# A change to a kernel

A Trainium2 kernel in raw Bass for eight cores. Each change is traced through the code before it is run; then its result is given, and at the end why.

## The inputs

From the reference program:

~~~python
kernel_name = 'mk_decoder_postln_d2_seqx_r8_bf7d46'
~~~

The reference program's inputs, by name, type and shape, before any split over the cores:

~~~text
x: float32 [32, 128, 128]
ctx_1024: float32 [32, 128, 128]
fside_BxSx4_0: float32 [32, 128, 4]
L0_attn_Wq: float32 [128, 128]
L0_attn_bq: float32 [128]
L0_attn_Wk: float32 [32, 128]
L0_attn_bk: float32 [32]
L0_attn_Wv: float32 [32, 128]
L0_attn_bv: float32 [32]
L0_attn_Wo: float32 [128, 128]
L0_attn_bo: float32 [128]
L0_xattn_Wq: float32 [128, 1024]
L0_xattn_Wk: float32 [128, 1024]
L0_xattn_Wv: float32 [128, 1024]
L0_xattn_Wo: float32 [1024, 128]
L0_ffn_switch_w: float32 [128, 8]
L0_ffn_switch_b: float32 [8]
L0_ffn_w1: float32 [8, 128, 512]
L0_ffn_b1: float32 [8, 512]
L0_ffn_w2: float32 [8, 512, 128]
L0_ffn_b2: float32 [8, 128]
L1_attn_w_qkv: float32 [3072, 128]
L1_attn_w_out: float32 [128, 1024]
L1_attn_b_out: float32 [128]
L1_xattn_Wq: float32 [1024, 128]
L1_xattn_bq: float32 [1024]
L1_xattn_Wk: float32 [1024, 128]
L1_xattn_bk: float32 [1024]
L1_xattn_Wv: float32 [1024, 128]
L1_xattn_bv: float32 [1024]
L1_xattn_Wo: float32 [128, 1024]
L1_xattn_bo: float32 [128]
L1_xattn_Wg: float32 [16, 8]
L1_xattn_bg: float32 [16]
L1_ffn_router_w: float32 [128, 8]
L1_ffn_router_b: float32 [8]
L1_ffn_w1: float32 [8, 128, 512]
L1_ffn_b1: float32 [8, 512]
L1_ffn_w2: float32 [8, 512, 128]
L1_ffn_b2: float32 [8, 128]
~~~

## The kernel

This version passes the check below. Parts that the changes do not touch are left out, as marked.

~~~python
from contextlib import ExitStack
import numpy as np
import concourse.bass as bass
from concourse import mybir
F32 = mybir.dt.float32
BF16 = mybir.dt.bfloat16
F32R = mybir.dt.float32r
ALU = mybir.AluOpType
ACT = mybir.ActivationFunctionType
AX = mybir.AxisListType
NCORES = 8
NB = 32 // NCORES
S = 128
D = 128
H = 16
G = 4
HG = H // G
# ... lines 18 to 24 left out
CLIP = 1e-6
# ... lines 26 to 59 left out
class Core:
    def __init__(self, nc, stack, dram):
# ... lines 62 to 66 left out
        self.bank = [stack.enter_context(nc.psum_tensor(f"bank{i}", [128, 512], F32)) for i in range(8)]
# ... lines 68 to 92 left out
        self.shifted_mem = self.sb("shifted_mem", [128, 2, HG * S])
        self.probs_mem = self.sb("probs_mem", [128, G, HG * S])
        self.probsT_mem = self.sb("probsT_mem", [128, HG, S])
# ... lines 96 to 104 left out
    def sb(self, name, shape, dt=F32, stack=None):
        return (stack or self.stack).enter_context(self.nc.sbuf_tensor(name, shape, dt))
# ... lines 107 to 116 left out
def value_weights(core, layer, old_read=()):
    def scalar(act):
        def quarter(k, g):
            if g == 2 * (1 - layer):
# ... lines 121 to 123 left out
                act.activation(core.wv_high[:, :], core.lev_w[2], ACT.Copy).then_inc(core.s_wvh, 1)
# ... lines 125 to 146 left out
class Geometry:
# ... lines 148 to 152 left out
    def __init__(self, core, emb, scratch):
# ... lines 154 to 162 left out
        self.boxes = part(BOXES)
# ... lines 164 to 180 left out
    def load(self, sp):
        sp.dma_start(self.boxes, self.dram["boxes_wide"]).then_inc(self.s_in, 16)
# ... lines 183 to 187 left out
    def pair(self, t, q):
        return t[:, q * self.W:(q + 1) * self.W]
    def by_pairs(self, t, q, r0, r1):
        return self.pair(t, q)[r0:r1].rearrange("p (n m) -> p n m", n=self.NJ)
    def grid(self, t, q, r0, r1):
        return t[r0:r1, q * S:(q + 1) * S].rearrange("p (a n) -> p a n", a=1).broadcast_to([r1 - r0, self.NJ, S])
    def columns(self, t, q, r0, r1):
        return t[r0:r1, q * self.NJ:(q + 1) * self.NJ].rearrange("p (n a) -> p n a", a=1)\
            .broadcast_to([r1 - r0, self.NJ, S])
    def gpsimd(self, pool):
        K, pos = self.K, self.pos
        def prepare():
# ... lines 200 to 204 left out
            pool.tensor_scalar(self.size, self.size, 1.0, 1.0, ALU.mult, ALU.add)
            pool.tensor_scalar(self.size_j, self.size_j, 1.0, 1.0, ALU.mult, ALU.add).then_inc(self.s_pre, 1)
# ... lines 207 to 209 left out
            pool.tensor_scalar(lo[0:K], lo[0:K], 0.5, 0.0, ALU.mult, ALU.add)
            pool.tensor_scalar(lo_j[0:K], lo_j[0:K], 0.5, 0.0, ALU.mult, ALU.add).then_inc(self.s_pre, 1)
        def distance(q):
# ... lines 213 to 218 left out
            pool.tensor_tensor(t, t, self.grid(self.size, q, 0, K), ALU.mult).then_inc(self.s_dist, 1)
        def angle(q, part):
            t, m, off, n = self.pair(pos, q), self.pair(self.turns, q), self.pair(self.off, q), 7 * q
            if part == 0:
                pool.wait_ge(self.s_log, 2)
                pool.wait_ge(self.s_diff, q + 1)
                pool.tensor_scalar(t, t, 100.0, 0.0, ALU.mult, ALU.add).then_inc(self.s_ang, 1)
                pool.wait_ge(self.s_ang, n + 1)
                pool.tensor_scalar(m, t, float(1 / (2 * np.pi)), MAGIC, ALU.mult, ALU.add).then_inc(self.s_ang, 1)
                pool.wait_ge(self.s_ang, n + 2)
                pool.tensor_scalar(m, m, 1.0, -MAGIC, ALU.mult, ALU.add).then_inc(self.s_ang, 1)
            else:
                for step, turn in enumerate((TWO_PI_HI, TWO_PI_LO)):
                    pool.wait_ge(self.s_ang, n + 3 + 2 * step)
                    pool.tensor_scalar(off, m, -turn, 0.0, ALU.mult, ALU.add).then_inc(self.s_ang, 1)
# ... lines 234 to 245 left out
    def vector(self, v):
        K, pos = self.K, self.pos
        def floor(q):
            t = self.pair(pos, q)[0:K]
            v.wait_ge(self.s_dist, 2 * q + 2)
            v.scalar_tensor_tensor(out=t, in0=t, scalar=-1.0, in1=t, op0=ALU.mult, op1=ALU.max)\
# ... lines 252 to 258 left out
        def bound(q):
            t = self.pair(pos, q)
# ... lines 261 to 263 left out
            v.scalar_tensor_tensor(out=self.pair(self.cosines, q), in0=t, scalar=-1.0, in1=t, op0=ALU.mult,
# ... lines 265 to 277 left out
    def scalar(self, act):
        K = self.K
        def logs():
# ... lines 281 to 285 left out
            act.preload_act_table(ACT.Exp)
        def quarter(k, g):
# ... lines 288 to 292 left out
            elif (k, g) == COSINE_AT:
                act.activation(self.cosines, self.cosines, ACT.Sin, bias=self.quarter_turn[:, :], scale=-1.0)\
# ... lines 295 to 297 left out
class Tail:
    def __init__(self, core, st, name, bank, bias=None, router=None, x_ready=None, b0=0, done=0):
        self.core, self.bank, self.bias, self.router, self.x_ready = core, bank, bias, router, x_ready
        self.b0, self.done = b0, done
        self.steps = 3 + (bias is not None)
        sb = lambda n, shape: core.sb(f"{name}{b0}_{n}", shape, stack=st)
# ... lines 304 to 323 left out
    def residual(self, v, b):
# ... lines 325 to 332 left out
        if self.bias is not None:
            v.tensor_tensor(self.res[:, :], self.res[:, :], self.bias, ALU.add).then_inc(self.res_step, 1)
# ... lines 335 to 345 left out
    def normalise(self, v, b):
        v.wait_ge(self.rstd_ready, b + 1)
        v.tensor_scalar(self.tokens(self.core.x_all, b), self.res[:, :], self.mv[:, 0:1], self.rstd[:, 0:1],
                        ALU.subtract, ALU.mult).then_inc(self.xn_ready, 1)
# ... lines 350 to 352 left out
    def move_xT(self, act, b, bank):
        act.wait_ge(self.x_turned, b + 1)
        act.activation(self.tokens(self.core.xT_all, b), bank, ACT.Copy).then_inc(self.x_moved, 1)
# ... lines 356 to 365 left out
        pe.wait_ge(self.x_moved, b + 1)
        pe.wait_ge(self.logits_moved, b + 1)
class Phase:
    def __init__(self, tensor=None, scalar=None, vector=None, gpsimd=None):
        self.tensor, self.scalar, self.vector, self.gpsimd = tensor, scalar, vector, gpsimd
def rope_phase(core, st, scratch):
    dram = core.dram
    HD, VW = 8, 32
    sb = lambda n, shape: core.sb(f"rope_{n}", shape, stack=st)
    sem = lambda n: core.sem(f"rope_{n}")
# ... lines 376 to 382 stand in the diff
    top = sb("top", [128, 2, HG])
    ctx = sb("ctx", [128, 2, H, HD])
    ctxT = sb("ctxT", [128, S])
    first = sb("first", [128, 2 * 192 + 2 * HD])
    wqkv, bqkv = first[:, 0:192], first[:, 192:384]
    cos, sin = first[:, 384:384 + HD], first[:, 384 + HD:384 + 2 * HD]
    out_w = sb("out_w", [128, 2 * D])
    wo, bias = out_w[:, 0:D], out_w[:, D:2 * D]
    z = sb("z", [128, 192])
# ... lines 392 to 395 left out
    raw = sb("raw", [128, HG, S])
# ... lines 397 to 399 left out
    s_prj = [sem("projected0"), sem("projected1")]
    s_mov = [sem("moved0"), sem("moved1")]
# ... lines 402 to 404 left out
    s_scores = sem("scores_ready")
    s_top = sem("top_ready")
    s_exp = sem("exp_ready")
    s_turn = sem("probs_turned")
# ... lines 409 to 417 left out
    tail = Tail(core, st, "rope", bank_t, bias[:, :], None, lambda b: (core.s_x, 16 * X_LOADS))
    core.take_banks(0, bank0=(s_exp, G * NB), bank1=(s_exp, G * NB), bank2=(s_pT, G * NB), bank3=(s_raw, NB),
                    bank4=(s_mov[0], 2 * NB), bank5=(s_mov[1], NB), bank6=(s_cTm, NB), bank7=(tail.x_moved, NB))
# ... lines 421 to 428 left out
    def tensor(pe):
        def project(b, part):
            if part == 0:
                if b > 0:
                    pe.wait_ge(s_mov[0], 2 * b)
                pe.matmul(bank_j[0][:, 0:192], core.xT_all[:, b * S:(b + 1) * S], wqkv[:, :],
                          start=True, stop=True).then_inc(s_prj[0], 1)
            if part == 2:
                pe.wait_ge(s_pad, b + 1)
                if b > 0:
                    pe.wait_ge(s_mov[1], b)
                for r in range(4):
                    mm = pe.transpose(bank_j[1][:, r * S:(r + 1) * S],
                                      qpad[:, 4 * r:4 * r + 4, :].rearrange("p h d -> p (h d)"), core.ident[:, :])
                mm.then_inc(s_prj[1], 1)
# ... lines 444 to 460 stand in the diff
                mm = pe.transpose(bank_p[:, g * S:(g + 1) * S], probs[:, i, g, :], core.ident[:, :])
            mm.then_inc(s_turn, 1)
        def weigh_values(b):
            pe.wait_ge(s_pT, HG * (b + 1))
            if b > 0:
                pe.wait_ge(s_raw, b)
            pe.wait_ge(s_val, b + 1)
            for g in range(G):
                mm = pe.matmul(bank_o[32 * g:32 * g + 32, :], val[:, b % 2, g, :],
                               probsT[:, g, :, :].rearrange("p i n -> p (i n)"), start=True, stop=True)
            mm.then_inc(s_ctx, 1)
        def turn_back(b):
# ... lines 473 to 475 left out
            for i in range(HG):
# ... lines 477 to 490 left out
        def warm(n):
            zero = kT[:, 1, :, :].rearrange("p g n -> p (g n)").bitcast(BF16)
            for _ in range(n):
                pe.matmul(bank_o[:, :], zero[:, 0:128], zero[:, 0:512], start=True, stop=True)
        def quarter(k, g):
            if k == -1:
                if g == 0:
                    pe.wait_ge(s_ones, 1)
                    warm(5)
                    pe.wait_ge(s_w, 16 * FIRST_LOADS)
                    pe.wait_ge(s_ones, 4)
                project(0, g)
                if g in (0, 2):
                    warm(5)
# ... lines 505 to 512 stand in the diff
                turn_context(k - 2)
            if g == 2 and 0 <= k - 1 < NB:
                weigh_values(k - 1)
            if g == 1 and 2 <= k < NB + 2:
                project_out(k - 2)
            if g >= 2 and k < NB:
                turn_probs(k, g - 2)
            elif g < 2 and 0 <= k - 1 < NB:
                turn_probs(k - 1, g + 2)
# ... lines 522 to 526 left out
    def vector(v):
        def rotate(b):
            v.wait_ge(s_prj[0], 2 * b + 1)
            if b > 0:
                v.wait_ge(s_val, b)
            v.tensor_tensor(z[:, :], bank_j[0][:, 0:192], bqkv[:, :], ALU.add).then_inc(s_mov[0], 1)
            v.wait_ge(s_mov[0], 2 * b + 1)
            z3 = z[:, 0:160].rearrange("p (h d) -> p h d", d=HD)
            zc3 = zc[:, :].rearrange("p (h d) -> p h d", d=HD)
            zs3 = zs[:, :].rearrange("p (h d) -> p h d", d=HD)
            def wide(t, a, e):
                return t[:, a:e].rearrange("p (a d) -> p a d", a=1).broadcast_to([128, 20, e - a])
            v.tensor_tensor(zc3, z3, wide(cos, 0, 8), ALU.mult)
            v.tensor_tensor(zs3[:, :, 0:4], z3[:, :, 1:8:2], wide(sin, 0, 4), ALU.mult)
            v.tensor_tensor(zs3[:, :, 4:8], z3[:, :, 0:8:2], wide(sin, 4, 8), ALU.mult).then_inc(s_rope, 1)
            v.wait_ge(s_rope, b + 1)
            def by_group(t3):
                return t3.rearrange("p (g i) d -> p g i d", g=G)
            v.tensor_tensor(qpad[:, :, 0:8].rearrange("p (i g) d -> p g i d", g=G),
                            by_group(zc3[:, 0:16, :]), by_group(zs3[:, 0:16, :]), ALU.add)
            v.tensor_tensor(kpad[:, :, 0:8], zc3[:, 16:20, :], zs3[:, 16:20, :], ALU.add).then_inc(s_pad, 1)
# ... lines 548 to 563 stand in the diff
            i4 = inv_all[:, :].rearrange("p (g i a) -> p g i a", g=G, a=1)
            v.wait_ge(s_back, b + 1)
            v.reciprocal(i4, o4[:, :, :, HD:HD + 1]).then_inc(s_inv, 1)
            v.wait_ge(s_inv, b + 1)
            v.tensor_tensor(ctx[:, b % 2, :, :].rearrange("p (g i) d -> p g i d", g=G),
                            o4[:, :, :, 0:HD], i4.broadcast_to([128, G, HG, HD]), ALU.mult).then_inc(s_norm, 1)
        def quarter(k, g):
# ... lines 571 to 576 stand in the diff
                    v.memset(kpad[:, :, :], 0.0).then_inc(s_ones, 1)
                    v.wait_ge(s_ones, 4)
                    v.wait_ge(s_w, 16 * FIRST_LOADS)
                    v.wait_ge(core.started, 1)
                empty(0, g)
# ... lines 582 to 589 stand in the diff
                tail.normalise(v, k - 2)
            if k + 1 < NB:
                empty(k + 1, g)
            if g == 3 and 0 <= k - 1 < NB:
                scale_context(k - 1)
        return quarter
# ... lines 596 to 606 stand in the diff
        def move_probs(b, i):
            act.wait_ge(s_turn, HG * b + i + 1)
            if b > 0:
                act.wait_ge(s_ctx, b)
            act.activation(probsT[:, :, i, :], bank_p[:, :].rearrange("p (g n) -> p g n", g=G), ACT.Copy)\
                .then_inc(s_pT, 1)
        def exponentials(b, g):
# ... lines 614 to 623 stand in the diff
            act.activation(ctxT[:, :], bank_b[:, 0:S], ACT.Copy).then_inc(s_cTm, 1)
        def move_raw(b):
            act.wait_ge(s_ctx, b + 1)
            if b > 0:
                act.wait_ge(s_back, b)
            act.activation(raw[:, :, :].rearrange("p i n -> p (i n)"), bank_o[:, :], ACT.Copy).then_inc(s_raw, 1)
        def quarter(k, g):
            if k == -1:
                if g == 0:
                    act.wait_ge(core.started, 1)
                    act.preload_act_table(ACT.Exp)
# ... lines 635 to 660 left out
def cross_phase(core, st, layer, x_before, xT_before, router, emb=None, scratch=None,
                fold_after=None, rest_free=None):
    dram = core.dram
    boxes = layer == 1
    w = "x1" if boxes else "x0"
    B0, BEND = NB * layer, NB * (layer + 1)
    HD, CH, VW, FILLS = 64, 8, 65, 3
    sb = lambda n, shape, dt=F32: core.sb(f"cross{layer}_{n}", shape, dt, stack=st)
    sem = lambda n: core.sem(f"cross_{n}")
    bank_s, bank_p, bank_t = core.bank[0:2], core.bank[2], core.bank[6]
    bank_o = core.bank[7 if boxes else 3]
    bank_g = [core.bank[5], core.bank[3]]
    qT = core.qT_mem[:, :, 0:CH * S].rearrange("p a (c n) -> p a c n", c=CH)
    kT = core.kT_mem[:, :, 0:CH * S].rearrange("p a (c n) -> p a c n", c=CH)
    val = core.val_mem[:, :, 0:H * VW].rearrange("p a (h d) -> p a h d", h=H)
    shifted = core.shifted_mem[:, :, :].rearrange("p a (h n) -> p a h n", h=HG)
    probs = core.probs_mem[:, :, :].rearrange("p g (h n) -> p g h n", h=HG)
# ... lines 678 to 681 left out
    top = sb("top", [128, 2, HG])
    inv = sb("inv", [128, HG])
# ... lines 684 to 686 left out
    s_prj = [sem("projected0"), sem("projected1")]
    s_mov = [sem("moved0"), sem("moved1")]
    s_scores = sem("scores_ready")
    s_top = sem("top_ready")
    s_shift = sem("shifted")
    s_exp = sem("exp_ready")
    s_turn = sem("probs_turned")
# ... lines 694 to 700 left out
    bias = None
    if boxes:
        KB = 96
        bias = sb("out_bias", [128, D])
# ... lines 705 to 721 left out
        wl += [(bq[:, :], dram["x1_bq"]), (bk[:, :], dram["x1_bk"]), (bv[:, :], dram["x1_bv"]),
               (bias[:, :], broadcast_rows(dram["x1_bo"], 128)),
               (wbox[:, :, :].rearrange("p h j -> p (h j)"), dram["x1_wbox_sel"]),
               (bg_rest[:, :], broadcast_rows(dram["x1_bg"], KB))]
    tail = Tail(core, st, "cross", bank_t, bias[:, :] if boxes else None, (rw[:, :], rb[:, :]), x_before, B0,
                3 * B0)
    before = core.take_banks(
        1 + 3 * layer, bank0=(s_shift, G * BEND), bank1=(s_shift, G * BEND), bank2=(s_pT, G * BEND),
        bank4=(s_mov[1 if boxes else 0], FILLS * BEND), bank6=(tail.logits_moved, BEND),
        **(dict(bank7=(s_norm, G * BEND), bank5=(s_gated, G * NB), bank3=(s_gated, G * NB)) if boxes
           else dict(bank3=(s_norm, G * BEND), bank5=(s_mov[1], FILLS * BEND))))
    def bank_j(b, k):
        return core.bank[5 if k == 1 and (not boxes or b == B0) else 4]
    def head(g, i):
        return 8 * (g // 2) + 2 * i + g % 2
# ... lines 737 to 739 left out
    def load_weights(sp):
        if layer > 0:
            for k in range(2):
                sp.wait_ge(s_prj[k], FILLS * B0)
            sp.wait_ge(tail.out_ready, B0)
        for t, n in zip(core.att_w, "qk" if boxes else "qkv"):
# ... lines 746 to 752 left out
    def load_feats(sp, b):
        par = b % 2
        if b >= 2:
            sp.wait_ge(s_box, 2 * (b - 1))
        for trig in range(2):
            for kind in range(2):
                p, r = 64 * trig + 32 * kind, 64 * kind + 32 * par
                sp.dma_start(feats[p:p + 32, par, :, :].rearrange("p a n -> p (a n)"),
                             emb[b // 2, trig, r:r + 32, :]).then_inc(s_feats[par], 16)
    def tensor(pe):
        def fill(k, b, n):
            if boxes and b > B0 and k == 1:
                pe.wait_ge(s_mov[0], FILLS * b + n + 1)
            elif boxes and b > B0 and (b, n) != (B0 + 1, 0):
                pe.wait_ge(s_mov[1], FILLS * b + n)
            elif b > 0 or n > 0:
                pe.wait_ge(s_mov[k], FILLS * b + n)
        def project(b, part, banks):
# ... lines 771 to 775 left out
            for k in banks:
                fill(k, b, part)
                if part < 2:
                    wt = (wq, wk)[part]
                    source = (core.xT_all, core.cT_all)[part][:, c0:c0 + S]
                    for cc in range(4):
                        c = 4 * k + cc
                        mm = pe.matmul(bank_j(b, k)[:, cc * S:(cc + 1) * S], wt[:, c * 128:(c + 1) * 128], source,
                                       start=True, stop=True)
                elif boxes:
                    pe.wait_ge(s_cl, 1)
                    pe.wait_ge(core.s_wvl, 2)
                    mm = three_products(pe, bank_j(b, k)[:, :], [t[:, c0:c0 + S] for t in c_parts],
                                        [t[:, k * 512:(k + 1) * 512] for t in (core.wv_high, core.wv_low)])
                else:
                    mm = pe.matmul(bank_j(b, k)[:, :], core.cT_all[:, c0:c0 + S], wv[:, k * 512:(k + 1) * 512],
                                   start=True, stop=True)
                mm.then_inc(s_prj[k], 1)
        def scores(b, g):
            t, par = G * b + g, b % 2
# ... lines 796 to 808 stand in the diff
                pe.wait_ge(s_feats[par], 64 * (lb // 2 + 1))
                if lb == 0:
                    pe.wait_ge(s_mov[1], FILLS * (b + 1))
            if lb > 0 or g > 0:
                pe.wait_ge(s_gated, G * lb + g)
            h0 = 8 * (g // 2)
            for X in range(2):
                pe.matmul(bank_g[X][:, :], ones[:, :], bg_wide[:, h0:h0 + 8, :].rearrange("p h n -> p (h n)"),
                          start=True, stop=False, skip_group_check=True)
                for j in range(4):
                    out = bank_g[X][:, :].rearrange("p (h n) -> p h n", h=8)
                    mm = pe.matmul(out[:, :, 16 * j:16 * j + 16], feats[:, par, 4 * X + j, :],
                                   wbox[:, h0:h0 + 8, :], start=False, stop=(j == 3), skip_group_check=True)
            mm.then_inc(s_box, 1)
        def turn_probs(b, g):
            t = G * b + g
            if boxes:
                pe.wait_ge(s_gated, t - G * B0 + 1)
            else:
                pe.wait_ge(s_exp, t + 1)
            if t > 0:
                pe.wait_ge(s_pT, t)
            for i in range(HG):
                mm = pe.transpose(bank_p[:, i * S:(i + 1) * S], probs[:, g, i, :], core.ident[:, :])
            mm.then_inc(s_turn, 1)
        def weigh_values(b, g):
# ... lines 835 to 838 left out
            if g == 0:
                for k in range(2):
                    pe.wait_ge(s_mov[k], FILLS * (b + 1))
            for i in range(HG):
                mm = pe.matmul(bank_o[:, i * VW:(i + 1) * VW], probsT[:, i, :], val[:, b % 2, head(g, i), :],
# ... lines 844 to 876 left out
        def quarter(k, g):
            b = B0 + k
            now, last, older = 0 <= k < NB, 0 <= k - 1 < NB, k >= 2
# ... lines 880 to 885 left out
            if k == -1:
                if g == 0:
                    pe.wait_ge(s_w, 16 * len(wl))
                    pe.wait_ge(core.s_ctx, 16)
                    pe.wait_ge(core.att_loaded, 112 if boxes else 64)
                    if boxes:
# ... lines 892 to 895 left out
            if k == NB + 1:
                if g == 0:
                    turn_context(b - 2, 1)
                elif g == 1:
                    project_out(b - 2)
                elif g == 2:
                    turn_x(b - 2)
                else:
                    tail.route(pe, b - 2)
# ... lines 905 to 913 stand in the diff
            if k + 1 < NB and boxes and g > 0:
                project(b + 1, g - 1, (1,))
            if g == 0 and older and now:
                project_out(b - 2)
            if g == 3 and now:
                weigh_values(b, 0)
            elif g < 3 and last:
                weigh_values(b - 1, g + 1)
            if g == 3 and older:
                tail.route(pe, b - 2)
            if g >= 2 and now:
# ... lines 925 to 927 left out
            if g == 0 and older and not now:
                project_out(b - 2)
            if k + 1 < NB:
                project(b + 1, g, (0,) if boxes else (0, 1))
# ... lines 932 to 940 left out
    def vector(v):
        def empty(b, part):
            if part == 3:
                return
            par = b % 2
            v.wait_ge(s_prj[1], FILLS * b + part + 1)
            if part == 2:
                v.tensor_copy(val[:, par, 8:16, 0:HD], bank_j(b, 1)[:, :].rearrange("p (h d) -> p h d", d=HD))\
                    .then_inc(s_mov[1], 1)
                return
            dst = (qT, kT)[part][:, par, 4:8, :]
            if boxes:
                bb = (bq, bk)[part][:, 4:8].rearrange("p (c a) -> p c a", a=1).broadcast_to([128, 4, S])
                v.tensor_tensor(dst, bank_j(b, 1)[:, :].rearrange("p (c n) -> p c n", c=4), bb, ALU.add)\
                    .then_inc(s_mov[1], 1)
            else:
                v.tensor_copy(dst.rearrange("p c n -> p (c n)"), bank_j(b, 1)[:, :]).then_inc(s_mov[1], 1)
        def gate(b, g):
            lb = b - B0
            v.wait_ge(s_exp, G * b + g + 1)
            if g % 2 == 0:
                v.wait_ge(s_box, 2 * lb + g // 2 + 1)
            for X in range(2):
                p = probs[:, g, :, 64 * X:64 * X + 64]
                box = bank_g[X][:, :].rearrange("p (h n) -> p h n", h=8)[:, g % 2:8:2, :]
                ins = v.scalar_tensor_tensor(out=p, in0=box, scalar=CLIP, in1=p, op0=ALU.max, op1=ALU.mult)
            ins.then_inc(s_gated, 1)
        def shift(b, g):
            t = G * b + g
            sc = bank_s[g % 2][:, :].rearrange("p (h n) -> p h n", h=HG)
            v.wait_ge(s_scores, t + 1)
            v.tensor_reduce(top[:, g % 2, :], sc, AX.X, ALU.max).then_inc(s_top, 1)
            v.wait_ge(s_top, t + 1)
            if t >= 2:
                v.wait_ge(s_exp, t - 1)
            v.tensor_tensor(shifted[:, g % 2, :, :], sc, top[:, g % 2, :].rearrange("p (h a) -> p h a", a=1)
                            .broadcast_to([128, HG, S]), ALU.subtract).then_inc(s_shift, 1)
        def scale_context(b, g):
            t = G * b + g
            o3 = bank_o[:, 0:HG * VW].rearrange("p (h d) -> p h d", d=VW)
            v.wait_ge(s_ctx, t + 1)
            v.reciprocal(inv[:, :].rearrange("p (h a) -> p h a", a=1), o3[:, :, HD:VW]).then_inc(s_inv, 1)
            v.wait_ge(s_inv, t + 1)
            h0 = head(g, 0)
            v.tensor_tensor(ctx[:, b % 2, h0:h0 + 7:2, :], o3[:, :, 0:HD],
                            inv[:, :].rearrange("p (h a) -> p h a", a=1).broadcast_to([128, HG, HD]), ALU.mult)\
                .then_inc(s_norm, 1)
        def split_box_bias():
# ... lines 989 to 1001 left out
            for part in range(3):
                r = 32 * part
                v.tensor_copy(bg_wide[r:r + 1, :, :], bg_part[r:r + 1, part, :].rearrange("p (h n) -> p h n", n=1)
                              .broadcast_to([1, H, 64])).then_inc(s_bg, 1)
        def quarter(k, g):
            b = B0 + k
            now, last, older = 0 <= k < NB, 0 <= k - 1 < NB, k >= 2
# ... lines 1009 to 1012 left out
            if k == -2:
                if g == 1:
                    v.tensor_copy(bv_wide[:, :, :], bv[:, :].rearrange("p (c a) -> p c a", a=1)
                                  .broadcast_to([128, CH, 128])).then_inc(s_bias, 1)
                elif g == 3:
                    v.wait_ge(s_bias, 2)
                    v.tensor_tensor(bias[:, :], bias[:, :], bank_t[:, 3 * D:4 * D], ALU.add).then_inc(s_bias, 1)
                return
            if k <= 0 and g == 0:
                v.memset(val[:, (b + 1) % 2, :, HD:VW], 1.0)
            if k == -1:
                if g == 0:
                    v.wait_ge(s_w, 16 * len(wl))
                if not boxes:
# ... lines 1027 to 1036 left out
            if now:
# ... lines 1038 to 1040 left out
            if k + 1 < NB and boxes and g > 0:
# ... lines 1042 to 1046 left out
            if g == 3 and now:
# ... lines 1048 to 1050 left out
            if boxes and now:
                gate(b, g)
            if k + 1 < NB and not boxes:
                empty(b + 1, g)
        return quarter
    def scalar(act):
        def empty(b, part, k=0):
            if part == 3:
                return
            par = b % 2
            act.wait_ge(s_prj[k], FILLS * b + part + 1)
            if part == 2:
                act.activation(val[:, par, 8 * k:8 * k + 8, 0:HD],
                               bank_j(b, k)[:, :].rearrange("p (h d) -> p h d", d=HD), ACT.Copy)\
                    .then_inc(s_mov[k], 1)
                return
            dst = (qT, kT)[part]
            if not boxes:
                act.activation(dst[:, par, 0:4, :].rearrange("p c n -> p (c n)"), bank_j(b, k)[:, :], ACT.Copy)\
                    .then_inc(s_mov[k], 1)
                return
            for c in range(4):
                ins = act.activation(dst[:, par, 4 * k + c, :], bank_j(b, k)[:, c * S:(c + 1) * S], ACT.Identity,
                                     bias=(bq, bk)[part][:, 4 * k + c:4 * k + c + 1])
            ins.then_inc(s_mov[k], 1)
        def move_probs(b, g):
            act.wait_ge(s_turn, G * b + g + 1)
            if G * b + g > 0:
                act.wait_ge(s_ctx, G * b + g)
            act.activation(probsT[:, :, :].rearrange("p h n -> p (h n)"), bank_p[:, :], ACT.Copy)\
                .then_inc(s_pT, 1)
        def exponentials(b, g):
            t = G * b + g
            act.wait_ge(s_shift, t + 1)
            if t >= G:
                act.wait_ge(s_turn, t - 3)
            act.activation(probs[:, g, :, :].rearrange("p h n -> p (h n)"),
                           shifted[:, g % 2, :, :].rearrange("p h n -> p (h n)"), ACT.Exp,
                           scale=float(HD) ** -0.5).then_inc(s_exp, 1)
        def move_context(b, half):
# ... lines 1091 to 1093 left out
            act.activation(ctxT[:, 4 * half:4 * half + 4, :].rearrange("p c n -> p (c n)"), bank_t[:, :],
                           ACT.Copy).then_inc(s_cTm, 1)
        def quarter(k, g):
            b = B0 + k
            now, last, older = 0 <= k < NB, 0 <= k - 1 < NB, k >= 2
            if k <= -2:
                if (k, g) == (-3, 2):
                    act.wait_ge(*rest_free)
                    act.activation(c_parts[0][:, :], core.cT_all[:, :], ACT.Copy).then_inc(s_ch, 1)
                return
            if k == -1:
# ... lines 1105 to 1107 left out
                if boxes:
# ... lines 1109 to 1116 left out
            if now and boxes:
                exponentials(b, g)
            if g >= 2 and now:
# ... lines 1120 to 1122 left out
            if now and not boxes:
# ... lines 1124 to 1145 left out
    phase.projected = [(s, FILLS * BEND) for s in s_prj]
    return phase
class Experts:
# ... lines 1149 to 1151 left out
        sb, sem = core.sb, lambda n: core.sem("experts_" + n)
# ... lines 1153 to 1205 left out
    def load_w1(self, sp, layer, pair):
        n = E // 2 * layer + pair
        if n >= 2:
            sp.wait_ge(self.s_w1l, n - 1)
        sp.dma_start(self.w1[:, n % 2, :].rearrange("p (e f) -> p e f", e=2),
                     self.core.dram[f"f{layer}_w1"][2 * pair:2 * pair + 2].rearrange("e p f -> p e f"))\
# ... lines 1212 to 1219 left out
    def split(self, layer):
        def scalar(act):
            def quarter(k, g):
                n = E // 2 * layer + k
                if g == 1:
# ... lines 1225 to 1227 left out
                    act.activation(self.w1h[:, k, :], self.w1[:, n % 2, :], ACT.Copy).then_inc(self.s_w1h, 1)
# ... lines 1229 to 1238 left out
    def layer(self, layer, tail, tail_batches):
# ... lines 1240 to 1244 left out
        before = core.take_banks(2 + 3 * layer, bank0=(self.s_a, FC * STEPS * (layer + 1)),
                                 bank1=(self.s_a, FC * STEPS * (layer + 1)),
                                 **{f"bank{n}": (self.s_acc, STEPS * (layer + 1)) for n in at_y})
# ... lines 1248 to 1259 left out
        def tensor(pe):
            def hidden(tile, e, i):
# ... lines 1262 to 1265 left out
                for half in range(2):
                    if i > 0:
                        pe.wait_ge(self.s_a, FC * (i - 1) + 2 * half + 2)
                    for c in (2 * half, 2 * half + 1):
                        cs = slice((e % 2) * F + c * 128, (e % 2) * F + (c + 1) * 128)
# ... lines 1271 to 1300 left out
        def scalar(act):
            def high(tile):
                act.wait_ge(tail.x_moved, tail_batches + HB * (tile % HALVES + 1))
                act.activation(self.xh[:, tile % 2, :], tokens(core.xT_all, tile), ACT.Copy).then_inc(self.s_xh, 1)
            def exponentials(tile):
                act.wait_ge(self.s_gate, gate_steps(tile) + self.GATE_EXP[layer])
                if top2:
                    act.activation(self.m_e[:, :], self.m_d[:, :], ACT.Exp).then_inc(self.s_gexp, 1)
                else:
                    act.activation(self.t_b[:, :, :], self.t_c[:, :, :], ACT.Exp).then_inc(self.s_gexp, 1)
            def quarter(k, g):
# ... lines 1312 to 1324 left out
                for c in range(FC):
                    act.wait_ge(self.s_h, 2 * i + c // 2 + 1)
                    act.activation(self.hid[:, i % 2, c, :], hidden_chunk(c), func,
                                   bias=self.b1[:, layer, e, c:c + 1]).then_inc(self.s_a, 1)
                if e == E - 1 and not top2:
                    act.preload_act_table(ACT.Exp)
            return quarter
        def vector(v):
# ... lines 1333 to 1336 left out
            def choose(tile, part):
# ... lines 1338 to 1345 left out
                rank = self.order[:, :].rearrange("p (a e) -> p a e", a=1).broadcast_to([128, HB, E])
                def step(ins):
                    nonlocal n
                    n += 1
                    ins.then_inc(self.s_gate, 1)
                def did(ins):
                    step(ins)
                    v.wait_ge(self.s_gate, n)
                def wide(t):
                    return t[:, :].rearrange("p (b a) -> p b a", a=1).broadcast_to([128, HB, E])
                def first_of_largest(source, top, pick):
                    did(v.tensor_tensor(pick, source, wide(top), ALU.is_equal))
                    did(v.tensor_tensor(t_a[:, :, :], pick, rank, ALU.mult))
                    did(v.tensor_reduce(m_b[:, :], t_a[:, :, :], AX.X, ALU.max))
                    did(v.tensor_tensor(pick, t_a[:, :, :], wide(m_b), ALU.is_equal))
                if part == 0:
# ... lines 1362 to 1366 left out
                    if top2:
                        did(v.scalar_tensor_tensor(out=t_b[:, :, :], in0=gates, scalar=NEG, in1=lg, op0=ALU.mult,
# ... lines 1369 to 1371 left out
                elif not top2:
# ... lines 1373 to 1375 left out
                    did(v.tensor_tensor(gates, gates, wide(m_c), ALU.mult))
                else:
# ... lines 1378 to 1381 left out
                    step(v.tensor_tensor(gates, gates, wide(m_a), ALU.mult))
                    did(v.tensor_tensor(m_b[:, :], m_e[:, :], m_a[:, :], ALU.mult))
                    did(v.tensor_tensor(t_c[:, :, :], t_c[:, :, :], wide(m_b), ALU.mult))
                    did(v.tensor_tensor(gates, gates, t_c[:, :, :], ALU.add))
            def add_bias(tile, e):
# ... lines 1387 to 1390 left out
                for t in range(HB):
                    at = self.acc[:, tile % 2, t, :]
                    from_ = tokens(core.x_all, tile)[:, t * D:(t + 1) * D] if e == 0 else at
                    ins = v.scalar_tensor_tensor(out=at, in0=self.b2[:, e * D:(e + 1) * D],
                                                 scalar=self.gates[:, tile % 2, t, e:e + 1], in1=from_,
                                                 op0=ALU.mult, op1=ALU.add)
                ins.then_inc(self.s_bias, 1)
            def add_expert(i):
# ... lines 1399 to 1402 left out
                for t in range(HB):
                    at = self.acc[:, tile % 2, t, :]
                    ins = v.scalar_tensor_tensor(out=at, in0=y_half(i)[:, t * D:(t + 1) * D],
                                                 scalar=self.gates[:, tile % 2, t, e:e + 1], in1=at,
                                                 op0=ALU.mult, op1=ALU.add)
                ins.then_inc(self.s_acc, 1)
            def normalise(tile):
                v.wait_ge(self.s_acc, E * (tile + 1))
                for t in range(HB):
                    ins = v.bn_stats(self.stats[:, t, :], self.acc[:, tile % 2, t, :])
                ins.then_inc(self.s_norm, 1)
                core.wait_apart(v, self.s_norm, 2 * tile + 1)
                for t in range(HB):
                    ins = v.bn_aggr(self.mv[:, t, :], self.stats[:, t, :])
                ins.then_inc(self.s_norm, 1)
                v.wait_ge(self.s_rs, tile + 1)
                for t in range(HB):
                    ins = v.tensor_scalar(tokens(core.x_all, tile)[:, t * D:(t + 1) * D],
                                          self.acc[:, tile % 2, t, :], self.mv[:, t, 0:1], self.rstd[:, t:t + 1],
                                          ALU.subtract, ALU.mult)
                ins.then_inc(self.s_xn, 1)
# ... lines 1424 to 1465 left out
def levels_phase(core, st, x_before):
    dram = core.dram
    HD, CH = 64, 8
    PAIRS, COARSE = 48, 64
    WIDE = COARSE + S
    VW = HD + 4
    FILLS = 3
    sb = lambda n, shape, dt=F32: core.sb(f"levels_{n}", shape, dt, stack=st)
    sem = lambda n: core.sem(f"levels_{n}")
    bank_s, bank_j, bank_x = core.bank[2:4], core.bank[4:6], core.bank[6]
    bank_o, bank_t = core.bank[0:2], core.bank[7]
    qT = core.qT_mem[:, :, 0:CH * WIDE].rearrange("p a (c n) -> p a c n", c=CH)
    kT = core.kT_mem[:, :, 0:CH * WIDE].rearrange("p a (c n) -> p a c n", c=CH)
    val = core.val_mem[:, :, :].rearrange("p a (h d) -> p a h d", h=H)
    shifted = core.shifted_mem[:, :, :].rearrange("p a (h n) -> p a h n", h=16)
    probs = core.probs_mem[:, 0:2, :].rearrange("p a (h n) -> p a h n", h=16)
# ... lines 1482 to 1484 left out
    bias = sb("bias", [128, D])
# ... lines 1486 to 1491 left out
    top = sb("top", [128, 2, 16])
# ... lines 1493 to 1495 left out
    sums = sb("sums", [128, 2 * HG, 5])
    inv = sb("inv", [128, 2 * HG])
# ... lines 1498 to 1504 left out
    s_prj = [sem("projected0"), sem("projected1")]
    s_mov = [sem("moved0"), sem("moved1")]
    s_scores = sem("scores_ready")
    s_sh = sem("shift_step")
    s_shift = sem("shifted")
    s_exp = sem("exp_ready")
# ... lines 1511 to 1519 left out
    wl = [(bias[:, :], broadcast_rows(dram["a1_bo"], 128)),
# ... lines 1521 to 1523 left out
    tail = Tail(core, st, "levels", bank_t, bias[:, :], None, x_before)
    SETS = 7
    COARSE_STEPS = 5
    before = core.take_banks(3, bank0=(s_norm, G * NB), bank1=(s_norm, G * NB), bank2=(s_shift, 2 * NB),
                             bank3=(s_shift, 2 * NB), bank4=(s_mov[0], FILLS * NB), bank5=(s_mov[1], FILLS * NB),
                             bank6=(tail.x_moved, NB), bank7=(tail.res_step, tail.before(NB)))
    def heads(g):
        return [8 * (g % 2) + 2 * i + g // 2 for i in range(HG)]
# ... lines 1532 to 1539 left out
    def bank_to_store(copy, par, f):
        bank = bank_j[f % 2]
        h0 = 4 * (f % 2)
        if f < 4:
            return copy((qT, kT)[f // 2][:, par, h0:h0 + 4, COARSE:WIDE], bank[:, :].rearrange("p (c n) -> p c n", c=4))
        return copy(val[:, par, 2 * h0:2 * h0 + 8, 0:HD], bank[:, :].rearrange("p (h d) -> p h d", d=HD))
    def tensor(pe):
# ... lines 1547 to 1561 left out
        def scores(b, X):
            r, par = 64 * X, b % 2
            for j in range(2):
                pe.wait_ge(s_mov[j], FILLS * b + 2)
            if b > 0:
                pe.wait_ge(s_sh, 2 * (2 * (b - 1) + X) + 1)
            for c in range(CH):
                for j in range(4):
                    p = 32 * j
                    pe.matmul(bank_s[X][p:p + 32, 32 * c:32 * c + 32], qT[r:r + 64, par, c, COARSE + p:COARSE + p + 32],
                              kT[r:r + 64, par, c, COARSE + p:COARSE + p + 32], start=True, stop=True)
        def coarse_scores(b, X):
            r, par = 64 * X, b % 2
            pe.wait_ge(s_pool, COARSE_STEPS * (b + 1))
            for c in range(CH):
                q, k = qT[r:r + 64, par, c, :], kT[r:r + 64, par, c, :]
                for j in range(3):
                    p = 32 * j
                    out = bank_s[X][p:p + 32, 256 + 32 * c:288 + 32 * c].rearrange("p (a n) -> p a n", a=2)
# ... lines 1581 to 1583 left out
            mm.then_inc(s_scores, 1)
        def project(b, *fills):
            par = b % 2
            if 0 in fills:
                pe.wait_ge(s_xe, b + 1)
            for f in fills:
                k = f % 2
                if b > 0 or f >= 2:
                    pe.wait_ge(s_mov[k], FILLS * b + f // 2)
                if f < 4:
                    w = wq if f < 2 else wk
                    for cc in range(4):
                        c = 4 * k + cc
                        mm = pe.matmul(bank_j[k][:, cc * S:(cc + 1) * S], w[:, c * 128:(c + 1) * 128],
                                       xT_in[:, par, :], start=True, stop=True)
                else:
                    pe.wait_ge(s_xl, b + 1)
                    pe.wait_ge(core.s_wvl, 1)
                    mm = three_products(pe, bank_j[k][:, :], [t[:, :] for t in x_parts],
                                        [t[:, k * 512:(k + 1) * 512] for t in (core.wv_high, core.wv_low)])
                mm.then_inc(s_prj[k], 1)
        def weigh_values(b, g):
            X = g // 2
            pe.wait_ge(s_near, 2 * b + X + 1)
            pe.wait_ge(s_placed, 2 * b + X + 1)
            if g % 2 == 0:
                for j in range(2):
                    pe.wait_ge(s_mov[j], FILLS * (b + 1))
# ... lines 1612 to 1633 left out
        def quarter(k, g):
# ... lines 1635 to 1656 left out
            if g == 0:
                if k == 0:
                    claim(pe, before, 2, 3)
                    pe.wait_ge(s_set, SETS)
                    scores(0, 0)
# ... lines 1662 to 1674 left out
            elif g == 1:
                if k == 0:
                    scores(0, 1)
# ... lines 1678 to 1688 left out
            elif g == 2:
# ... lines 1690 to 1695 left out
                if k > 0 and more:
                    scores(k + 1, 0)
            else:
                if k == 0:
                    claim(pe, before, 0, 1)
                    weigh_values(0, 0)
                    scores(1, 0)
# ... lines 1703 to 1711 left out
                if more:
                    scores(k + 1, 1)
# ... lines 1714 to 1718 left out
    def scalar(act):
        def move_in(b):
            act.wait_ge(s_in, b + 1)
            act.activation(xT_in[:, b % 2, :], bank_x[:, (b % 2) * S:(b % 2 + 1) * S], ACT.Copy).then_inc(s_xe, 1)
        def high(b):
            act.wait_ge(s_xe, b + 1)
            if b > 0:
                for k in range(2):
                    act.wait_ge(s_prj[k], FILLS * b)
            act.activation(x_parts[0][:, :], xT_in[:, b % 2, :], ACT.Copy).then_inc(s_xh, 1)
        def exponentials(b, X):
            act.wait_ge(s_shift, 2 * b + X + 1)
            act.activation(probs[:, X, :, :].rearrange("p h n -> p (h n)"),
                           shifted[:, X, :, :].rearrange("p h n -> p (h n)"), ACT.Exp,
                           scale=float(HD) ** -0.5).then_inc(s_exp, 1)
        def empty(b, *fills):
            if b >= NB:
                return
            for f in fills:
                act.wait_ge(s_prj[f % 2], FILLS * b + f // 2 + 1)
                bank_to_store(lambda o, i: act.activation(o, i, ACT.Copy), b % 2, f).then_inc(s_mov[f % 2], 1)
        def move_context(b, half):
            act.wait_ge(s_cT, 2 * b + half + 1)
            act.activation(ctxT[:, 4 * half:4 * half + 4, :].rearrange("p c n -> p (c n)"), bank_t[:, :], ACT.Copy)\
# ... lines 1743 to 1795 left out
    def vector(v):
# ... lines 1797 to 1800 left out
        def shift(b, X):
            n = 2 * b + X
            sc = shifted[:, X, :, :].rearrange("p (l h) n -> p l h n", l=2)
            v.wait_ge(s_scores, n + 1)
            scores = bank_s[X][:, :].rearrange("p (l h n) -> p l h n", l=2, h=8)
            for level, scale in enumerate((1.0, level_scale[:, 0:1])):
                ins = v.scalar_tensor_tensor(
                    out=sc[:, level], in0=scores[:, level], scalar=scale,
                    in1=mask[:, level:level + 1, :].broadcast_to([128, 8, 32]), op0=ALU.mult, op1=ALU.add)
            ins.then_inc(s_sh, 1)
            v.wait_ge(s_sh, 2 * n + 1)
            v.tensor_reduce(top[:, X, :], shifted[:, X, :, :], AX.X, ALU.max).then_inc(s_sh, 1)
            v.wait_ge(s_sh, 2 * n + 2)
            v.tensor_tensor(shifted[:, X, :, :], shifted[:, X, :, :],
                            top[:, X, :].rearrange("p (h a) -> p h a", a=1).broadcast_to([128, 16, 32]),
                            ALU.subtract).then_inc(s_shift, 1)
        def spread(b, X):
            n = 2 * b + X
            v.wait_ge(s_exp, n + 1)
            near = probs[0:96, X, 8:16, 0:16].rearrange("p h (m a) -> p h m a", a=1)
            v.tensor_copy(fine[0:96, X, :, :].rearrange("p h (m a) -> p h m a", a=2),
                          near.broadcast_to([96, 8, 16, 2])).then_inc(s_fine, 1)
            for j in range(4):
                p = 32 * j
                v.transpose(probsT[p:p + 32, X, :, p:p + 32], probs[p:p + 32, X, 0:8, :])
            v.wait_ge(s_fine, 2 * n + 1)
            far = probs[0:96, X, 8:16, 16:24].rearrange("p h (m a) -> p h m a", a=1)
            f4 = fine[0:96, X, :, :].rearrange("p h (m a) -> p h m a", a=4)
            v.tensor_tensor(f4, f4, far.broadcast_to([96, 8, 8, 4]), ALU.add).then_inc(s_fine, 1)
# ... lines 1830 to 1833 left out
        def scale_context(b, X):
            n = 2 * b + X
            o3 = [bank_o[a][:, 0:HG * VW].rearrange("p (h d) -> p h d", d=VW) for a in range(2)]
            for a in range(2):
                v.wait_ge(s_ctx, G * b + 2 * X + a + 1)
                v.tensor_tensor(sums[:, a * HG:(a + 1) * HG, 0:4], o3[a][:, :, HD:VW],
                                level_w[:, :].rearrange("p (a q) -> p a q", a=1).broadcast_to([128, HG, 4]),
                                ALU.mult).then_inc(s_sum, 1)
# ... lines 1842 to 1846 left out
            for a in range(2):
                h0 = heads(2 * X + a)[0]
                v.tensor_tensor(ctx[:, b % 2, h0:h0 + 7:2, :], o3[a][:, :, 0:HD],
                                inv[:, a * HG:(a + 1) * HG].rearrange("p (h a) -> p h a", a=1)
                                .broadcast_to([128, HG, HD]), ALU.mult).then_inc(s_norm, 1)
        def quarter(k, g):
            if k == -1:
                if g == 2:
# ... lines 1855 to 1857 left out
                    for X in range(2):
                        v.memset(bank_s[X][96:128, 256:512], 0.0).then_inc(s_set, 1)
                    for par in range(2):
                        v.tensor_copy(val[:, par, :, HD:VW], quad[:, :].rearrange("p (a q) -> p a q", a=1)
                                      .broadcast_to([128, H, 4])).then_inc(s_set, 1)
# ... lines 1863 to 1897 left out
    def gpsimd(pool):
        def coarse(b, k):
# ... lines 1900 to 1902 left out
            for j in range(2):
                pool.wait_ge(s_mov[j], FILLS * b + k + 1)
# ... lines 1905 to 2117 left out
~~~

## The check

Each version is built for the chip and then run in the instruction-level simulator with its race detector on. The run must end, and the outputs must be finite and agree with the reference within bounds. A version can fail by a data race, a semaphore race, a deadlock, NaN or inf, wrong values, a read of memory that it has not written, or a refusal by the build. The simulator fills memory that was never written with NaN and refuses most reads of bytes that still belong to an earlier tile.

## Change 1, to the kernel above

~~~diff
--- before.py
+++ after.py
@@ -376,7 +376,8 @@
     bank_s, bank_p, bank_o, bank_j = core.bank[0:2], core.bank[2], core.bank[3], core.bank[4:6]
     bank_b, bank_t = core.bank[6], core.bank[7]
     qT = sb("qT", [128, 2, 4, S])
-    kT = sb("kT", [128, 2, G, S])
+    kT = sb("kT", [128, 2, 2, S])
+    own = sb("own", [128, 2])
     val = sb("val", [128, 2, 4, VW])
     probs = sb("probs", [128, G, HG, S])
     probsT = scratch.rearrange("p (g i n) -> p g i n", g=G, i=HG)
@@ -444,17 +445,22 @@
                 pe.wait_ge(s_mov[0], 2 * b + 1)
                 pe.transpose(bank_j[0][:, 0:S], kpad[:, :, :].rearrange("p h d -> p (h d)"),
                              core.ident[:, :]).then_inc(s_prj[0], 1)
-        def scores(b, i):
-            t, par = HG * b + i, b % 2
+        def scores(b, pair):
+            t, par = G * b + 2 * pair, b % 2
             pe.wait_ge(s_mov[0], 2 * (b + 1))
             pe.wait_ge(s_mov[1], b + 1)
             if t >= 2:
-                pe.wait_ge(s_exp, t - 1)
-            pe.matmul(bank_s[i % 2][:, :], qT[:, par, i, :], kT[:, par, :, :].rearrange("p g n -> p (g n)"),
-                      start=True, stop=True).then_inc(s_scores, 1)
+                pe.wait_ge(s_exp, t)
+            for i in range(2):
+                for r in range(2):
+                    mm = pe.matmul(bank_s[r][:, 2 * i * S:2 * (i + 1) * S], qT[64 * r:64 * r + 64, par, 2 * pair + i, :],
+                                   kT[64 * r:64 * r + 64, par, :, :].rearrange("p g n -> p (g n)"),
+                                   start=True, stop=True)
+                    if i == 1:
+                        mm.then_inc(s_scores, 1)
         def turn_probs(b, i):
             t = HG * b + i
-            pe.wait_ge(s_exp, t + 1)
+            pe.wait_ge(s_exp, G * b + 2 * (i // 2) + 2)
             if t > 0:
                 pe.wait_ge(s_pT, t)
             for g in range(G):
@@ -505,8 +511,8 @@
                 return
             if k == 0 and g == 0:
                 pe.wait_ge(core.s_x, 16 * X_LOADS)
-            if k < NB:
-                scores(k, g)
+            if k < NB and g % 2 == 0:
+                scores(k, g // 2)
             if g == 0 and k >= 3:
                 turn_x(k - 3)
             if g == 0 and 2 <= k < NB + 2:
@@ -548,16 +554,21 @@
         def empty(b, part):
             if part == 0:
                 rotate(b)
-            if part == 2:
+            if part == 3:
                 v.wait_ge(s_prj[1], b + 1)
                 v.tensor_copy(val[:, b % 2, :, 0:HD], z[:, 160:192].rearrange("p (h d) -> p h d", d=HD))\
                     .then_inc(s_val, 1)
+                v.wait_ge(s_prj[0], 2 * b + 2)
+                if b >= 2:
+                    v.wait_ge(s_scores, G * (b - 1))
+                v.tensor_tensor(kT[:, b % 2, :, :],
+                                bank_j[0][:, 0:S].rearrange("p (a n) -> p a n", a=1).broadcast_to([128, 2, S]),
+                                own[:, :].rearrange("p (g a) -> p g a", a=1).broadcast_to([128, 2, S]), ALU.mult)\
+                    .then_inc(s_mov[0], 1)
         def largest(b, g):
             t = G * b + g
             sc = bank_s[g % 2][:, :].rearrange("p (h n) -> p h n", h=HG)
             v.wait_ge(s_scores, t + 1)
-            if t >= 2:
-                v.wait_ge(s_exp, t - 1)
             v.tensor_reduce(top[:, g % 2, :], sc, AX.X, ALU.max, negate=True).then_inc(s_top, 1)
         def scale_context(b):
             o4 = bank_b[:, :].rearrange("p (i g d) -> p g i d", i=HG, g=G)
@@ -571,6 +582,9 @@
             if k == -1:
                 if g == 0:
                     v.memset(kT[:, :, :, :], 0.0).then_inc(s_ones, 1)
+                    for r in range(G):
+                        v.memset(own[32 * r:32 * r + 32, r % 2:r % 2 + 1], 1.0)
+                        v.memset(own[32 * r:32 * r + 32, 1 - r % 2:2 - r % 2], 0.0)
                     v.memset(val[:, :, :, HD + 1:VW], 0.0)
                     v.memset(val[:, :, :, HD:HD + 1], 1.0).then_inc(s_ones, 1)
                     v.memset(qpad[:, :, :], 0.0).then_inc(s_ones, 1)
@@ -582,8 +596,9 @@
                 return
             if (k, g) == (NB - 1, 3):
                 tail.normalise(v, k - 2)
-            if k < NB:
+            if k < NB and g % 2 == 0:
                 largest(k, g)
+                largest(k, g + 1)
             if g == 2 and 2 <= k < NB + 2:
                 tail.residual(v, k - 2)
             if g == 3 and 2 <= k < NB + 2 and k != NB - 1:
@@ -596,11 +611,6 @@
     def scalar(act):
         def empty(b, part):
             if part == 2:
-                act.wait_ge(s_prj[0], 2 * b + 2)
-                for g in range(G):
-                    r = slice(32 * g, 32 * g + 32)
-                    ins = act.activation(kT[r, b % 2, g, :], bank_j[0][r, 0:S], ACT.Copy)
-                ins.then_inc(s_mov[0], 1)
                 act.wait_ge(s_prj[1], b + 1)
                 act.activation(qT[:, b % 2, :, :].rearrange("p c n -> p (c n)"), bank_j[1][:, :], ACT.Copy,
                                scale=float(HD) ** -0.5).then_inc(s_mov[1], 1)
@@ -614,10 +624,12 @@
             t = G * b + g
             act.wait_ge(s_top, t + 1)
             if t >= G:
-                act.wait_ge(s_turn, t - 3)
-            for h in range(HG):
-                ins = act.activation(probs[:, g, h, :], bank_s[g % 2][:, h * S:(h + 1) * S], ACT.Exp,
-                                     bias=top[:, g % 2, h:h + 1])
+                act.wait_ge(s_turn, G * (b - 1) + 2 * (g // 2) + 2)
+            for i in range(2):
+                for at in range(2):
+                    n = 2 * i + at
+                    ins = act.activation(probs[:, 2 * (g // 2) + i, 2 * (g % 2) + at, :],
+                                         bank_s[g % 2][:, n * S:(n + 1) * S], ACT.Exp, bias=top[:, g % 2, n:n + 1])
             ins.then_inc(s_exp, 1)
         def move_context(b):
             act.wait_ge(s_cT, b + 1)
@@ -796,13 +808,15 @@
             for k in range(2):
                 pe.wait_ge(s_mov[k], FILLS * (b + 1) - 1)
             if t >= 2:
-                pe.wait_ge(s_shift, t - 1)
+                pe.wait_ge(s_shift, t)
             for i in range(HG):
-                h = head(g, i)
-                c, r = h // 2, HD * (h % 2)
-                mm = pe.matmul(bank_s[g % 2][:, i * S:(i + 1) * S], qT[r:r + HD, par, c, :],
-                               kT[r:r + HD, par, c, :], start=True, stop=True)
-            mm.then_inc(s_scores, 1)
+                for odd in range(2):
+                    h = head(g + odd, i)
+                    c, r = h // 2, HD * (h % 2)
+                    mm = pe.matmul(bank_s[odd][:, i * S:(i + 1) * S], qT[r:r + HD, par, c, :],
+                                   kT[r:r + HD, par, c, :], start=True, stop=True)
+                    if i == HG - 1:
+                        mm.then_inc(s_scores, 1)
         def box_weights(b, g):
             par, lb = b % 2, b - B0
             if g == 0:
@@ -905,9 +919,9 @@
                 return
             if k == 0:
                 claim(pe, before, *((0, 1), (), (2,), (7 if boxes else 3,))[g])
-            if now:
+            if now and g % 2 == 0:
                 scores(b, g)
-                if boxes and g % 2 == 0:
+                if boxes:
                     if k == 0 and g == 0:
                         claim(pe, before, 5, 3)
                     box_weights(b, g)
~~~

### Trace

1. Hunks in order.
- Rope tensors: `kT` goes from [128,2,4,128] to [128,2,2,128]; new `own` [128,2].
- Rope `scores(b, pair)`: four K=64 matmuls into `bank_s[r]`; waits on `s_exp`. `turn_probs` gets a new `s_exp` threshold.
- Rope PE quarter: scores at even g only.
- Rope vector `empty`: part 2 becomes part 3 and also writes `kT`. `largest` loses its `s_exp` wait.
- Vector prologue: memsets of `own`. Vector quarter: two `largest` calls at even g.
- Rope scalar: `empty` loses the `kT` copy; `exponentials` gets new probs indices and a new `s_turn` threshold.
- Cross `scores`: both banks at once, `s_shift >= t`; called at even g.

2. Head mapping in rope. `qpad` is filled as "p (i g) d", so slot i of `qT` holds group g at partitions 32g. `own[32 * r:32 * r + 32, r % 2:r % 2 + 1]` is 1 and the other column 0, so in rows 64r..64r+63 column 0 of `kT` keeps group 2r and column 1 keeps group 2r+1. The matmul (pair, i, r) puts head index 2·pair+i and groups 2r, 2r+1 at columns n = 2i+at of `bank_s[r]`. `exponentials` with g = 2·pair+r writes `probs[:, 2*(g//2)+i, 2*(g%2)+at, :]` from column n, with bias `top[:, g%2, n]`. For g=3, n=1: index 2, group 3, which is pair 1, i=0, r=1, at=1. `turn_probs` reads `probs[:, i, g, :]` in that same order. All 16 (i, g) slots are written once per batch, and the values match the old ones, since only zero products are dropped.

3. Is `own` complete before its first read? Its eight memsets sit between the first and second `s_ones` increments on the vector queue. That queue then runs `v.wait_ge(s_ones, 4)`, reached only after three later memsets complete on the strict FIFO engine. The first read is in `empty(0, 3)`. Starts 0, 32, 64, 96 with 32 partitions cover all rows, and 1-r%2 : 2-r%2 is 1:2 or 0:1. Both columns are written everywhere.

4. The new `tensor_tensor` takes in0 from `bank_j[0][:, 0:S]` in PSUM and in1 from `own` in SBUF, output [128,2,128] in SBUF. One PSUM tensor input is allowed by the Trainium skill's PSUM page, and shapes agree. The bank holds the transpose of all 128 columns of `kpad`, whose padding was zeroed, so 0 times it is finite.

5. `warm` takes `kT[:, 1, :, :]` as BF16: 2·128 fp32 are 512 bf16, exactly `zero[:, 0:512]`. The first vector write to parity 1 is `empty(1, 3)`, after `s_prj[0] >= 4`; PE increments that after the prologue's warm matmuls, in order. Lines 522 to 526 are left out.

6. Waits that left the scalar engine with the copy: `s_prj[0] >= 2b+2`, now on vector. The new copy increments `s_mov[0]`, so it counts z (2b+1) then kT (2b+2), both from vector. `project(b,0)` waits 2b, the `kpad` transpose waits 2b+1, `scores` 2(b+1). All hold their meaning. Scalar's remaining `qT` copy still waits `s_prj[1]`.

7. Could `kT` be overwritten while PE reads it? For b=2 vector waits `s_scores >= 4`, all of batch 0; for b=3, 8, all of batch 1. Each pair increments twice, four per batch. For b = 0, 1 there is no earlier reader but warm. Closed.

8. Moving the `val` copy to part 3: z is next written by `rotate(b+1)`, behind `v.wait_ge(s_val, b)` with its own b. `weigh_values(b)` waits `s_val >= b+1`. The parity's older reader, `weigh_values(b-2)`, is at PE quarter (b-1, 2) at the latest: `weigh_values(k-1)` with k=b-1. Is it before the copy? That quarter also holds `project(b, 2)`, whose place in the quarter is in left-out lines; the old copy had the same `s_prj[1]` wait. The added `s_prj[0] >= 2b+2` comes after the val copy, so it adds nothing there. The relation of copy to its semaphore is unchanged, and the copy now comes no earlier in vector's queue.

9. Score banks, rope. Pair 0 of batch 0 has no wait; pair 1 has t=2, `s_exp >= 2`, so both banks' exponentials are finished; batch 1, t=4, needs 4; the last, t=14, needs 14. Increments fall on i==1, r=0 then r=1. The Trainium skill's TensorE page says matmuls complete in program order, so `largest(b,0)` at t+1 sees bank 0 whole while PE may still write bank 1, another bank.

10. Do two row tiles ever share a bank? r=0 (rows 0-63) always writes bank 0 and r=1 always bank 1, so the PSUM page's row-tile collision cannot arise. `start=True` of i=1 clears bits only; i=0's data stays.

11. `largest` without its `s_exp` wait: does it overwrite `top[:, g%2]` too soon? `largest` for t=2 waits `s_scores >= 3`, given by matmuls behind PE's `s_exp >= 2`; t=3 needs 4, behind the same wait. Exponentials t-2 are therefore finished. Ordered through PE.

12. `probs` thresholds. Exponential (1,0) writes indices 0 and 1: `s_turn >= 4·0+0+2 = 2`, both turned. (1,2): 4, indices 2 and 3. Last batch (3,3): 8+2+2=12. `turn_probs(b,0)` and (b,1) wait 4b+2, (b,2) and (b,3) wait 4b+4: both writers of each index.

13. Deadlock in rope? PE quarter (k,2) waits `s_exp >= 4k+2`: exponential (k,1) needs `largest(k,1)`, issued on vector in (k,0) behind PE's (k,0) scores, and `s_turn` 4(k-1)+2, given in PE (k-1,3). Exponential (k,2) needs 4k turns, finished in PE (k,1). Vector `empty(k+1,3)` in (k,3) needs `project(k+1,2)`, whose own waits (`s_pad`, earlier `s_mov`) come from (k,0) and before. `scores(k+1,0)` then follows. Scalar's quarter order is left out; nothing printed forms a cycle.

14. Bank release: `bank0`, `bank1` at `s_exp` 16 and `bank4` at `s_mov[0]` 8 are still the totals, and each now follows the last reader, vector for bank 4.

15. Cross scores. For even g, `head(g+odd, i)` is 8(g/2)+2i+odd, so r = 64·odd and bank odd: one row tile per bank. `shift(b, g+odd)` reads `bank_s[(g+odd)%2]` after `s_scores` t+1 or t+2, and the increments at i=3 come in that order. `s_shift >= t`: t=2 needs both earlier shifts; layer 1 begins at t=16 with 16; last t=30 needs 30. `claim` of (0,1) precedes the first.

16. Cycle in cross? PE (k,2) now needs shift (b,1), which needs scores from (k,0) and exponential t-2 of the previous batch. That exponential's `s_turn` is t-3-type, given by quarter (k-1) or earlier work. `box_weights` still runs at g 0 and 2, its `s_gated` waits unchanged. Vector lines 1038 to 1040 are left out.

17. Cross WAR on `qT`/`kT`: scores move earlier in the queue, still before `project(b+1, ...)` of the other parity. Space: `kT` shrinks by 2048 bytes and `own` adds 8, so nothing overflows. Which later tensors come to lie over the shifted addresses is decided in left-out lines.

18. Weighed: no fault found. The riskiest new access is the pair of banks rewritten together while `top` loses its own wait; `pe.wait_ge(s_exp, t)` closes it in rope and `pe.wait_ge(s_shift, t)` in cross. What stays open is the hidden quarter order and memory reuse. The forecast is a pass.

Verdict before the run: it passes the check (chance of passing: 86 in 100).

### Result

The version passed the check. It also gave the right result on a Trainium2 chip.

## Why change 1 passed

A near version deadlocked:

~~~text
DeadlockException: Deadlock detected!
simulate(): machine quiescent with 44 timeline(s) still parked — deadlock:
  core 0 I-175: parked on SemWait { wait: SyncWait { sync_type: semaphore, id: 161, ant_name: Some("rope_padded"), wait_mode: sem_ge_imm, wait_value: Some(1), wait_reg: None }, receive_overhead_ns: 29 }
  core 0 I-3271: parked on SemWait { wait: SyncWait { sync_type: semaphore, id: 157, ant_name: Some("rope_projected1"), wait_mode: sem_ge_imm, wait_value: Some(1), wait_reg: None }, receive_overhead_ns: 8 }
[cut]
~~~

From that version to this one:

~~~diff
--- before.py
+++ after.py
@@ -583,7 +583,7 @@
                 if g == 0:
                     v.memset(kT[:, :, :, :], 0.0).then_inc(s_ones, 1)
-                    for g in range(G):
-                        v.memset(own[32 * g:32 * g + 32, g % 2:g % 2 + 1], 1.0)
-                        v.memset(own[32 * g:32 * g + 32, 1 - g % 2:2 - g % 2], 0.0)
+                    for r in range(G):
+                        v.memset(own[32 * r:32 * r + 32, r % 2:r % 2 + 1], 1.0)
+                        v.memset(own[32 * r:32 * r + 32, 1 - r % 2:2 - r % 2], 0.0)
                     v.memset(val[:, :, :, HD + 1:VW], 0.0)
                     v.memset(val[:, :, :, HD:HD + 1], 1.0).then_inc(s_ones, 1)
~~~

The easiest place to break is the vector prologue at `k == -1`, `g == 0`. The memset loop for `own` stands inside `quarter(k, g)`, and `empty(0, g)` follows it in the same call. That call must still receive 0, because `if part == 0:` is the only way to `rotate(b)`, and `rotate(0)` carries the `s_pad` increment to 1. The loop header `for r in range(G):` keeps this right: it writes the bands without rebinding `g`.

The near version used `for g in range(G):`. A Python loop variable stays bound after its loop, so `g` was 3 and the call became `empty(0, 3)`. Vector then waited for `s_prj[1]` at 1. PE increments that only after `pe.wait_ge(s_pad, b + 1)`, and `rotate(0)` was no longer ahead of vector's wait. The message shows PE's end: I-175 waits for `rope_padded` at 1, likely PE, and I-3271 for `rope_projected1` at 1, likely scalar, whose `empty` has the same wait as vector's. The deciding rule comes from the code (Python scoping); the message agrees with the cycle. The rename alone separates the two versions. The values stored in `own` are the same in both.

The trace in hindsight. The forecast was right, but no step tested whether the new loop changes the `g` used by `empty(0, g)`. Step 3 checked only bytes, ranges and queue order, and step 13 ran the deadlock argument without the `k == -1` prologue.

Three statements are false. Step 3: "three later memsets"; four follow `own`, three of them with increments. Step 5: "The first vector write to parity 1 is `empty(1, 3)`"; the prologue memset of `kT` writes it first, and PE waits for it with `pe.wait_ge(s_ones, 1)`. Step 17: the cross scores are not all "still before `project(b+1, ...)`"; `scores(b, 2)` is issued in quarter (k, 2), after `project(b + 1, 0, ...)` of quarter (k, 0). This is harmless, because batch b+1 uses the other parity and the fills of batch b+2 come later in PE's queue.

Steps 5, 8, 13, 16 and 17 touched left-out lines. The pass settles their doubts about order and memory reuse for the simulator, and the chip gave the right result. Steps 9 to 12 and 15 closed the paired-bank risks correctly.

To carry over. When a change adds a Python loop inside an emitter function whose argument is used later in the same call, check that the loop variable does not rebind that argument. Then follow the first call to the wait or increment it selects.
